# A change to a kernel

A Trainium2 kernel in raw Bass. Each change is traced through the code before it is run; then its result is given, and at the end why.

## The inputs

From the reference program:

~~~python
kernel_name = 'mk_conv_preact_d4_conv_nchw16_832dc0'
~~~

The reference program's inputs, by name, type and shape:

~~~text
x: float32 [8, 16, 512, 512]
L0_conv_w: float32 [16]
L0_conv_b: float32 [1]
L1_conv_w_real: float32 [16, 16, 3, 3]
L1_conv_w_imag: float32 [16, 16, 3, 3]
L1_conv_b_real: float32 [16]
L1_conv_b_imag: float32 [16]
L2_conv_weight_int8: float32 [16, 16, 3, 3]
L2_conv_scale_weight: float32 [16]
L2_conv_bias: float32 [16]
L3_conv_weight: float32 [16, 16, 3, 3]
~~~

## The kernel

This version passes the check below. Parts that the changes do not touch are left out, as marked.

~~~python
import concourse.bass as bass
from concourse import mybir
from contextlib import ExitStack
import numpy as np
C, H, W = 16, 512, 512
BANDS = 8
J = H // BANDS
P = 128
ITEMS = J + 1
HALF = W // 2
NQ = W // 8
NE = HALF // 2 + 1
NO = HALF // 2
# ... lines 14 to 91 left out
def wait_alone(eng, sem, value, passed):
    eng.wait_ge(sem, value)
    eng.sem_inc(passed, 1)
def program(nc, x, w0, b0, w1r, w1i, b1r, b1i, w2, sw2, b2, w3, out):
# ... lines 96 to 99 left out
    B = x.shape[0]
    consts = {k: nc.inline_tensor(v, name="c_" + k).ap() for k, v in tables().items()}
    gscr = nc.dram_tensor("row_weights", (ITEMS, P, GW), f16, kind="Internal").ap()
    x2s = nc.dram_tensor("after_layer1", (B, H, C, W), f32, kind="Internal").ap()
    ctx = ExitStack()
    with ctx:
# ... lines 106 to 109 left out
        def sem(name, c=ctx):
            return c.enter_context(nc.semaphore(name))
        saved = sb("saved", [P, B, 3])
        ident = sb("ident", [P, P])
        chain = sem("dve_chain")
        links = [0]
        passed = sem("passed")
# ... lines 117 to 123 left out
        with ExitStack() as p1:
# ... lines 125 to 136 left out
            inv_even = sb("inv_even", [P, 2, 2, HALF], f16, p1)
            inv_odd = sb("inv_odd", [P, 2, 2, HALF], f16, p1)
# ... lines 139 to 145 left out
            setup_in = sem("setup_in", p1)
            loaded = sem("loaded", p1)
            def image_view(b):
                return x[b].rearrange("c (s j) w -> (c s) j w", s=BANDS)
            with ExitStack() as p0:
# ... lines 151 to 163 left out
                edge = sb("edge", [P, 4, 3, 3, C], f32, p0)
# ... lines 165 to 168 left out
                masks_ready = sem("masks_ready", p0)
                comp_ready = sem("comp_ready", p0)
                hi_ready = sem("hi_ready", p0)
                lo_ready = sem("lo_ready", p0)
                edge_ready = sem("edge_ready", p0)
                stored = [sem(f"rows_stored{k}", p0) for k in range(2)]
                edge_stored = sem("edge_stored", p0)
# ... lines 176 to 187 left out
                with nc.Block() as block:
                    @block.sync
                    def _(sp):
                        for dst, src in loads:
                            sp.dma_start(whole(dst), src).then_inc(setup_in, 16)
                        for src, dst in ((w1r, vr), (w1i, vi), (w0, mix0c)):
                            flat = whole(dst) if len(dst.shape) == 2 else whole(dst).rearrange("p a b o -> p (a b o)")
                            sp.dma_start(flat, src.unsqueeze(1).broadcast_to([C, BANDS, flat.shape[1]])).then_inc(setup_in, 16)
                        for dst, src in ((bre, b1r), (bim, b1i)):
                            sp.dma_start(whole(dst), src.rearrange("(c a) -> c a", a=1).unsqueeze(1).broadcast_to([C, BANDS, 1])).then_inc(setup_in, 16)
# ... lines 198 to 211 left out
                    def _(act):
                        act.wait_ge(setup_in, n_setup)
                        for c in range(J // 4):
                            if c:
                                act.wait_ge(loaded, 16 * c)
                            act.dma_start(Xf[:, 4 * c:4 * c + 4], image_view(0)[:, 4 * c:4 * c + 4]).then_inc(loaded, 16)
                    @block.vector
                    def _(dve):
# ... lines 220 to 225 left out
                        link(nc.vector.tensor_tensor(mix0[:, :].rearrange("p (o s) -> p o s", s=BANDS),
                                                     mix0c[:, :].unsqueeze(2).broadcast_to([P, C, BANDS]),
                                                     bandmask[:, :].unsqueeze(1).broadcast_to([P, C, BANDS]), ALU.mult))
# ... lines 229 to 236 left out
                        def put(dst, k, src, sign):
                            link(nc.vector.tensor_scalar(dst[:, :, k], src, float(sign), None, ALU.mult))
# ... lines 239 to 244 left out
                        for e, (a, re, im, sr, si) in enumerate(((0, vr, vi, 1, 1), (0, vi, vr, -1, 1),
                                                                 (2, vr, vi, 1, 1), (2, vi, vr, 1, -1))):
                            for k, src, sign in ((0, im[:, a], -si), (1, re[:, a], sr), (2, im[:, a], si)):
                                link(nc.vector.tensor_scalar(edge[:, e, :, k], src, float(sign), None, ALU.mult))
                        for e in range(4):
                            dst = edgef if e == 0 else edget
                            link(nc.vector.tensor_tensor(dst[:, :].rearrange("p (x s) -> p x s", s=BANDS),
                                                         edge[:, e].rearrange("p a b o -> p (a b o)").unsqueeze(2).broadcast_to([P, 144, BANDS]),
                                                         edgemask[:, e].unsqueeze(1).broadcast_to([P, 144, BANDS]), ALU.mult))
# ... lines 254 to 293 left out
            with ExitStack() as pm:
# ... lines 295 to 323 left out
                sumw = sb("sumw", [P, 2, C, BANDS], f32, pm)
# ... lines 325 to 343 left out
                def s_(n):
                    return sem(n, pm)
# ... lines 346 to 368 left out
                def _(sp):
                    for k in range(4):
                        sp.sem_inc(stored[k], 16)
                    def row_weights(b, u, k):
                        if isinstance(u, int) and u < 4:
# ... lines 374 to 378 left out
                    def store(b, j, k, n):
                        wait_alone(sp, stored[k], (b * (J // 4) + n + 1) * 16, passed)
                        sp.wait_ge(z_free, b * ITEMS + j + 2)
                        sp.dma_start(x2s[b].rearrange("(s j) c w -> j c s w", s=BANDS)[j], Xf[:, j]).then_inc(stored[k], 16)
                    def load(b, c, more):
                        wait_alone(sp, loaded, (b * (J // 4) + c) * 16, passed)
                        wait_alone(sp, tile_stats, (b - 1) * J + c * 4 + 4, passed)
                        if more:
                            sp.dma_start(Xf[:, bass.ds(c * 4, 4)], image_view(b)[:, bass.ds(c * 4, 4)]).then_inc(loaded, 16)
                        else:
                            sp.sem_inc(loaded, 16)
                    def group(b, g, c, weights, more, skip_load=False):
# ... lines 391 to 395 left out
                        if not skip_load:
                            load(b + 1, g * 4 + c - 1, more)
                    def image(b, more):
                        for u in range(4):
                            row_weights(b, u, u)
                        for c in range(4):
                            group(b, 0, c, True, more, c == 0)
                        with sp.Fori(1, J // 16 - 1) as g:
                            for c in range(4):
                                group(b, g, c, True, more)
                        for c in range(4):
                            group(b, J // 16 - 1, c, c < 3, more)
                        for k in range(4):
                            wait_alone(sp, stored[k], (b * (J // 4) + J // 4 + 1) * 16, passed)
                        load(b + 1, J // 4 - 1, more)
# ... lines 411 to 415 left out
                def _(pool):
# ... lines 417 to 422 left out
                    def sum_weights(b, j, k, first):
                        if not first:
# ... lines 425 to 450 left out
                def _(act):
# ... lines 452 to 455 left out
                    def squares(b, j, k):
                        act.wait_ge(x1_done, b * J + j + 1)
                        act.wait_ge(sq_done, b * J + j + 1)
                        nc.scalar.activation(unused[:, (k + 2) % 4], Xf[:, j], ACT.Square, bias=mean_x[:, 1:2],
                                             accum_out=sq1[:, bass.ds(j, 1)]).then_inc(sq_done, 1)
                    def normal(b, u, k):
                        if isinstance(u, int) and u == 0:
# ... lines 463 to 467 left out
                    def step(b, i, k, on):
# ... lines 469 to 474 left out
                        if on(1):
                            act.wait_ge(f_done, b * ITEMS + i)
                            scale = (EDGE_XH_SCALE / F_SCALE if isinstance(i, int) and i == 1
# ... lines 478 to 482 left out
                        if on(2):
                            act.wait_ge(yt_done, b * ITEMS + i - 1)
                            scale = (EDGE_Y_SCALE / (EDGE_XH_SCALE * G_SCALE) if isinstance(i, int) and i == 2
# ... lines 486 to 494 left out
                        if isinstance(i, int) and i == 3:
# ... lines 496 to 525 left out
                def _(pe):
# ... lines 527 to 531 left out
                    def mix(b, half, j, k):
                        if half == 0:
                            pe.wait_ge(y_free, b * J + j + 1)
                        elif not (isinstance(j, int) and j < 4):
# ... lines 536 to 538 left out
                        nc.tensor.matmul(pM[:, k], mix0s[:, :], Xf[:, j], start=True, stop=True).then_inc(y_done, 1)
                    def row_sums(b, j, k, first, last):
                        pe.wait_ge(x1_done, b * J + j + 1)
# ... lines 542 to 548 stand in the diff
                    def step(b, i, k4, on):
                        k, o = k4 % 2, (k4 + 1) % 2
                        q = b * ITEMS
                        if on(0):
                            pe.wait_ge(fold_ready, q + i + 1)
                            if not (isinstance(i, int) and i == 0):
# ... lines 555 to 558 left out
                        if on(1):
# ... lines 560 to 563 left out
                            spectrum = pF[:, 0, 0:2 * NE].rearrange("p (a m) -> p a m", m=NE)
                            for dst, tab, chunks in ((spectrum[:, :, 0:NE:2], fwd_even0, (0,)),
                                                     (spectrum[:, :, 1:NE:2], fwd_even1, (1,)),
# ... lines 567 to 573 stand in the diff
                                pe.wait_ge(xh_lo, q + i - 1)
                            s = (k4 + 2) % 4
                            if isinstance(i, int):
# ... lines 577 to 584 left out
                            odd = {r: 2 * NE + r * (NO + 1) for r in range(2)}
                            for col, terms in ((0, ((0, odd, 0), (1, even, 0), (2, odd, 1))),
                                               (2 * P, ((0, even, 0), (1, odd, 1), (2, even, 1)))):
                                n = 0
                                for d, part, off in terms:
                                    for r in range(2):
                                        a = part[r] + off
                                        g0 = d * GB + (P if r == 0 else 0)
# ... lines 593 to 599 stand in the diff
                            for n, (d, a, g0, h) in enumerate(terms):
                                g1 = h * 3 * GB + d * GB + g0
                                m = nc.tensor.matmul(pY[:, 1, 0:2], gw[:, s, g1:g1 + P], xh[:, k, :, a],
                                                     start=n == 0, stop=n == 5)
                            m.then_inc(yt_done, 1)
                        if on(3):
                            edge = isinstance(i, int) and i == 3
                            if not on(2):
                                pe.wait_ge(yt_lo, q + i - 2)
                            if not edge:
                                pe.wait_ge(z_free, q + i - 3)
                                s = (k4 + 1) % 4
# ... lines 612 to 621 stand in the diff
                        g = groups["g"]
                        return g if k4 >= 2 else g - 1
                    pe.wait_ge(pads_ready, 2)
# ... lines 625 to 654 left out
                def _(dve):
# ... lines 656 to 670 left out
                    def x1_tile(b, j, k):
                        dve.wait_ge(leaky_done, b * J + j + 1)
                        nc.vector.scalar_tensor_tensor(out=Xf[:, j], in0=pM[:, k], scalar=k0[:, :], in1=Xf[:, j],
                                                       op0=ALU.add, op1=ALU.add,
                                                       accum_out=sum1[:, bass.ds(j, 1)]).then_inc(x1_done, 1)
                    def next_stats(b, n, k, c):
                        if k == 0:
                            dve.wait_ge(loaded, ((b + 1) * (J // 4) + c + 1) * 16)
                        nc.vector.bn_stats(stats_x[:, n], Xf[:, n])
                    def step(link, b, i, k, on):
# ... lines 681 to 685 left out
                        if on(1):
                            dve.wait_ge(xh_hi, q + i)
                            scale = (EDGE_XH_SCALE / F_SCALE if isinstance(i, int) and i == 1
                                     else XH_SCALE / (X_SCALE * F_SCALE))
                            def odd(h):
# ... lines 691 to 693 left out
                            nc.vector.scalar_tensor_tensor(out=odd(1), in0=pF[:, 1, 0:2 * NO].rearrange("p (t m) -> p t m", t=2),
                                                           scalar=scale, in1=odd(0), op0=ALU.mult,
                                                           op1=ALU.subtract).then_inc(xh_lo, 1)
                        if on(2):
                            dve.wait_ge(yt_hi, q + i - 1)
                            scale = (EDGE_Y_SCALE / (EDGE_XH_SCALE * G_SCALE) if isinstance(i, int) and i == 2
# ... lines 700 to 707 left out
                        if on(3) and isinstance(i, int) and i == 3:
# ... lines 709 to 716 left out
                        elif on(3):
# ... lines 718 to 728 left out
                            nc.vector.tensor_reduce(tmax[:, bass.ds(j, 1)], Xf[:, j], AX, ALU.max)
                            nc.vector.tensor_reduce(tmin[:, bass.ds(j, 1)], Xf[:, j], AX, ALU.min).then_inc(tile_stats, 1)
                    N_IMAGE = 176
                    dve.wait_ge(pads_ready, 2)
                    for c in range(AHEAD):
                        dve.wait_ge(loaded, (c + 1) * 16)
                        for j in range(4 * c, 4 * c + 4):
                            nc.vector.bn_stats(stats_x[:, j], Xf[:, j])
                    with dve.Fori(0, B) as b:
                        base = b * N_IMAGE + links[0]
                        link = Chain(base)
                        for c in range(AHEAD, J // 4):
                            dve.wait_ge(loaded, (b * (J // 4) + c + 1) * 16)
# ... lines 742 to 744 left out
                        dve.sem_inc(passed, 1)
# ... lines 746 to 755 left out
                        dve.sem_inc(passed, 1)
                        with dve.Fori(0, J // 4) as g:
                            for k in range(4):
                                j = g * 4 + k
                                dve.wait_ge(y_done, b * 2 * J + j + 1)
                                nc.vector.tensor_reduce(tmax[:, bass.ds(j, 1)], pM[:, k], AX, ALU.max)
                                nc.vector.tensor_reduce(tmin[:, bass.ds(j, 1)], pM[:, k], AX, ALU.min).then_inc(y_free, 1)
# ... lines 763 to 766 left out
                        link(nc.vector.tensor_reduce(ext_row[:, :], pS[0:2, 0:P].rearrange("p (c s) -> p c s", s=BANDS), AX, ALU.max))
                        nc.vector.tensor_copy(ext_rows[:, :].rearrange("p (c s) -> p c s", s=BANDS),
                                              ext_row[:, :].unsqueeze(2).broadcast_to([2, C, BANDS])).then_inc(small_in, 1)
# ... lines 770 to 796 left out
                        wait_alone(dve, x1_done, (b + 1) * J, passed)
# ... lines 798 to 800 left out
                        wait_alone(dve, sq_done, (b + 1) * J + 4, passed)
# ... lines 802 to 813 left out
                        dve.sem_inc(passed, 1)
# ... lines 815 to 827 left out
                        wait_alone(dve, tile_stats, (b + 1) * J, passed)
# ... lines 829 to 841 left out
        RING = 8
        LAG = 4
        OUT = 5
        with ExitStack() as p2:
            X = sb("X2", [P, J, W], f32, p2)
            gmean2 = sb("gmean2", [P, P], f32, p2)
            perm = sb("perm", [P, P], f32, p2)
            ones = sb("ones", [1, P], f32, p2)
            half_pow = sb("half_pow2", [P, 1], f32, p2)
            taps2 = sb("taps2", [P, 3, P], f16, p2)
            halo2 = sb("halo2", [96, P], f16, p2)
            taps3 = sb("taps3", [P, 3, 2, P], f16, p2)
            halo3 = sb("halo3", [96, 3, P], f16, p2)
            bias2 = sb("bias2", [P, 1], f32, p2)
            wscale2 = sb("wscale2", [P, 1], f32, p2)
            oscale2 = sb("oscale2", [P, 1], f32, p2)
            per_chan = sb("per_chan", [P, B, 3], f32, p2)
            qscale = sb("qscale", [P, B], f32, p2)
            qbias = sb("qbias", [P, B], f32, p2)
            amax = sb("amax", [P, 2], f32, p2)
            arow = sb("arow", [1, 2], f32, p2)
# ... lines 863 to 874 stand in the diff
                tapmask = sb("tapmask", [P, 3, BANDS], f32, p0)
                acc = sb("acc", [P, 3, P], f32, p0)
                tmp = sb("tmp", [P, 3, P], f32, p0)
# ... lines 878 to 881 left out
                in_ = sem("setup2_in", p0)
                zeroed = sem("zeroed", p0)
                to_pe = sem("setup2_to_pe", p0)
                from_pe = sem("setup2_from_pe", p0)
                with nc.Block() as block:
                    @block.sync
                    def _(sp):
                        n = 0
                        def load(dst, src):
                            nonlocal n
                            n += 16
                            sp.dma_start(dst, src).then_inc(in_, 16)
                        load(gmean2[:, :], consts["gmean2"])
                        load(perm[:, :], consts["perm"])
                        load(tapmask[:, :, :], consts["tapmask"])
                        for dst, src in ((w2c, w2), (w3c, w3)):
                            load(dst[:, :].rearrange("p b a o -> p (b a o)"),
                                 src.rearrange("c b a o -> c (b a o)").unsqueeze(0).broadcast_to([BANDS, C, 144]))
                        for dst, src in ((bias2, b2), (wscale2, sw2)):
                            load(dst[:, :], src.rearrange("(c a) -> c a", a=1).unsqueeze(0).broadcast_to([BANDS, C, 1]))
                        load(hi_rows[:, :], consts["hi_rows"])
                        sp.wait_ge(zeroed, 1)
                        load(hs2[0:3 * C, 0:C], w2[:, :, 0])
                        load(hs2[3 * C:6 * C, P - C:P], w2[:, :, 2])
                        for d in range(3):
                            load(hs3[0:3 * C, d, 0:C], w3[:, d, 0].unsqueeze(1).broadcast_to([C, 3, C]))
                            load(hs3[3 * C:6 * C, d, P - C:P], w3[:, d, 2].unsqueeze(1).broadcast_to([C, 3, C]))
                        sp.wait_ge(in_, n)
                        sp.sem_inc(in_, 1)
                    n_in = 16 * (3 + 4 + 1 + 8) + 1
# ... lines 912 to 922 stand in the diff
                        nc.vector.memset(hs2[:, :], 0.0)
                        nc.vector.memset(hs3[:, :, :], 0.0)
# ... lines 925 to 928 left out
                        for w, hi, lo in ((w2c, taps2[:, :, :], None), (w3c, taps3[:, :, 0, :], taps3[:, :, 1, :])):
                            for d in range(3):
                                for a in range(3):
                                    dst = acc if a == 0 else tmp
                                    link(nc.vector.tensor_tensor(dst[:, d].rearrange("p (s o) -> p s o", o=C),
                                                                 w[:, d, a].unsqueeze(1).broadcast_to([P, BANDS, C]),
                                                                 tapmask[:, a].unsqueeze(2).broadcast_to([P, BANDS, C]), ALU.mult))
                                    if a:
                                        link(nc.vector.tensor_tensor(acc[:, d], acc[:, d], tmp[:, d], ALU.add))
                            if lo is not None:
                                link(nc.vector.tensor_scalar(acc[:, :], acc[:, :], W_SCALE, None, ALU.mult))
                            link(nc.vector.tensor_copy(hi, acc[:, :]))
                            if lo is not None:
# ... lines 942 to 973 left out
            with ExitStack() as pm:
# ... lines 975 to 992 left out
                def s_(n):
                    return sem(n, pm)
# ... lines 995 to 1008 left out
                def on2(i):
                    return lambda n: 0 <= i - n < J
                def on3(i):
                    return lambda n: (0 <= i - n < NORM3) if n == 0 else (1 <= i - n <= J)
                @block.sync
# ... lines 1014 to 1022 stand in the diff
                        above, below = (k + 1) % RING, (k - 1) % RING
                        def taps(rows):
                            return bass.AP(tensor=rows.tensor, offset=rows.offset, ap=[[RING * (W + 2), C], [1, 3], [1, W]])
                        if on(-1) and on(0):
                            sp.dma_start(qhalo[0:3 * C, above], taps(q[P - C:P, k, 0:W])).then_inc(qhalo_in[above], 16)
                        if isinstance(i, int) and i == 0:
# ... lines 1029 to 1038 left out
                        if on(1):
                            sp.dma_start(xhalo[3 * C:6 * C, below], xs[0:C, k]).then_inc(xhalo_in[below], 16)
                    def store(b, v, k):
# ... lines 1042 to 1055 stand in the diff
                        with sp.Fori(1, J // RING - 1) as g:
                            for k in range(RING):
                                halos2(b, g * RING + k, k, lambda n: True)
                        for i in range(J - RING, J + 1):
                            halos2(b, i, i % RING, on2(i))
                        def chunk_of(g, k):
# ... lines 1062 to 1076 stand in the diff
                    image(B - 1, False)
                    for k in range(4):
                        sp.wait_ge(out_stored[k], (B * J // 4 + 1) * 16)
                @block.gpsimd
                def _(pool):
# ... lines 1082 to 1090 left out
                    with pool.Fori(0, B) as b:
                        pool.wait_ge(var_ready, b + 1)
                        nc.gpsimd.tensor_tensor(rstd[:, :], var[:, 1:2], half_pow[:, :], ALU.pow).then_inc(rstd_done, 1)
                        with pool.Fori(0, NORM3 // 2) as g:
                            for k in range(2):
# ... lines 1096 to 1108 stand in the diff
                                                 scale=qscale[:, bass.ds(b, 1)]).then_inc(scaled_ready, 1)
                        if on(OUT + 1):
                            j = i - OUT - 1
                            act.wait_ge(sq3_done, b * J + j + 1)
                            act.wait_ge(x3_ready, b * J + j + 1)
                            nc.scalar.activation(unused[:, (k - OUT - 1) % 4], X[:, j], ACT.Square, bias=bias2[:, :],
                                                 accum_out=sq3[:, bass.ds(j, 1)]).then_inc(sq3_done, 1)
                    def add_bias(t):
                        nc.scalar.activation(X[:, t], X[:, t], ACT.Identity, bias=bias2[:, :]).then_inc(bias_added, 1)
                    def step3(b, i, k, on):
                        if on(0):
                            if not (isinstance(i, int) and (i == 0 or i + 1 >= J)):
                                add_bias(i + 1)
                            if not (isinstance(i, int) and i < 2):
                                wait_alone(act, lo_ready, b * NORM3 + i - 1, passed)
                            t = i % J if isinstance(i, int) else i
                            if not (isinstance(i, int) and i >= J):
                                wait_alone(act, bias_added, b * J + t + 1, passed)
                            nc.scalar.activation(xn[:, k % 2, 1:W + 1], X[:, t], ACT.Identity, bias=bs3[:, :],
                                                 scale=rs3[:, :]).then_inc(xn_ready, 1)
                        t = i - 1
                        if not isinstance(t, int) or 0 <= t < NORM3:
                            act.wait_ge(pads3_ready, b * NORM3 + t + 1)
                            if not (isinstance(t, int) and t < RING):
                                act.wait_ge(conv3_done, b * J + t - (RING - 1))
                            nc.scalar.activation(xs[:, (k - 1) % RING, 0:3:2], xn[:, (k - 1) % 2].unsqueeze(1).broadcast_to([P, 2, W + 2]),
# ... lines 1135 to 1147 stand in the diff
                        for i in range(RING + 1):
                            step3(b, i, i % RING, on3(i))
                        for i in range(RING + 1, 2 * RING):
                            step3(b, i, i % RING, on3(i))
                        with act.Fori(2, J // RING - 1) as g:
                            for k in range(RING):
                                step3(b, g * RING + k, k, lambda n: True)
                        for i in range(J - RING, NORM3 + 1):
                            step3(b, i, i % RING, on3(i))
                @block.tensor
                def _(pe):
                    pe.sem_inc(conv2_done, CONV2_CREDIT)
                    def step2(b, i, k, on, g):
                        if on(LAG):
                            v, slot = i - LAG, (k - LAG) % RING
                            pe.wait_ge(qhalo_in[slot], (b * (J // RING) + g + (k - LAG) // RING + 1) * 32)
                            pe.wait_ge(q_ready, b * J + v + 1)
                            if not (isinstance(v, int) and v < 4):
                                pe.wait_ge(x3_ready, b * J + v - 3)
                            bank = pC[:, slot % 4]
                            for d in range(3):
                                nc.tensor.matmul(bank, taps2[:, d], q[:, slot, d:d + W], start=d == 0, stop=False)
                            nc.tensor.matmul(bank, halo2[:, :], qhalo[:, slot], start=False, stop=True).then_inc(conv2_done, 1)
                    def step3(b, i, k, on, g):
                        if on(LAG):
                            v, slot = i - LAG, (k - LAG) % RING
                            pe.wait_ge(xhalo_in[slot], (b * (J // RING) + g + (k - LAG - 1) // RING + 1) * 32)
                            pe.wait_ge(lo_ready, b * NORM3 + v + 1)
                            if not (isinstance(v, int) and v < 5):
                                pe.wait_ge(x4_ready, b * J + v - 4)
                            bank = pC[:, slot % 4]
                            for d in range(3):
                                for n, (wh, h) in enumerate(((0, 0), (0, 1), (1, 0))):
                                    nc.tensor.matmul(bank, taps3[:, d, wh], xs[:, slot, h, d:d + W], start=d == 0 and n == 0, stop=False)
                            for d in range(3):
                                m = nc.tensor.matmul(bank, halo3[:, d], xhalo[:, slot, d:d + W], start=False, stop=d == 2)
                            m.then_inc(conv3_done, 1)
                    with pe.Fori(0, B) as b:
                        for i in range(RING):
                            step2(b, i, i, on2(i), i // RING)
                        with pe.Fori(1, J // RING - 1) as g:
                            for k in range(RING):
                                step2(b, g * RING + k, k, lambda n: True, g)
                        for i in range(J - RING, J + LAG):
                            step2(b, i, i % RING, on2(i), i // RING)
                        pe.wait_ge(stats_in, b + 1)
                        nc.tensor.matmul(pS[:, 0:2], gmean2[:, :], mv[:, :], start=True, stop=True).then_inc(stats_out, 1)
                        for i in range(RING + 1):
                            step3(b, i, i % RING, on3(i), i // RING)
                        for i in range(RING + 1, 2 * RING):
                            step3(b, i, i % RING, on3(i), i // RING)
                        with pe.Fori(2, J // RING - 1) as g:
                            for k in range(RING):
                                step3(b, g * RING + k, k, lambda n: True, g)
                        for i in range(J - RING, J + LAG + 1):
                            step3(b, i, i % RING, on3(i), i // RING)
                @block.vector
                def _(dve):
                    N_IMAGE = 7
                    def step2(b, i, k, on):
                        if on(0):
                            dve.wait_ge(scaled_ready, b * J + i + 1)
                            nc.vector.tensor_scalar(xn[:, k % 2, 0:W], scaled[:, k % 4], 127.0, -127.0, ALU.min,
                                                    ALU.max).then_inc(clipped, 1)
                        if on(OUT):
                            j = i - OUT
                            dve.wait_ge(conv2_done, b * J + j + 1 + CONV2_CREDIT)
                            nc.vector.scalar_tensor_tensor(out=X[:, j], in0=pC[:, (k - OUT) % 4], scalar=oscale2[:, :], in1=X[:, j],
                                                           op0=ALU.mult, op1=ALU.add,
                                                           accum_out=sum3[:, bass.ds(j, 1)]).then_inc(x3_ready, 1)
                        if on(0):
                            dve.wait_ge(clipped, b * J + i + 1)
                            dve.wait_ge(conv2_done, b * J + i + 1)
                            nc.vector.tensor_scalar(q[:, k, 1:W + 1], xn[:, k % 2, 0:W], MAGIC, -MAGIC, ALU.add,
                                                    ALU.add).then_inc(q_ready, 1)
                    def step3(b, i, k, on, g):
                        t = i - 1
                        if not isinstance(t, int) or 0 <= t < NORM3:
                            dve.wait_ge(hi_ready, b * NORM3 + t + 1)
                            nc.vector.tensor_tensor(xs[:, (k - 1) % RING, 1], xn[:, (k - 1) % 2], xs[:, (k - 1) % RING, 0],
                                                    ALU.subtract).then_inc(lo_ready, 1)
                        if on(OUT):
                            v = i - OUT
                            tile = v % J if isinstance(v, int) else v
                            dve.wait_ge(conv3_done, b * J + v)
                            dve.wait_ge(out_stored[(k - OUT) % 4], (b * (J // 4) + g * 2 + (k - OUT - 1) // 4 + 1) * 16)
                            nc.vector.scalar_tensor_tensor(out=result[:, (k - OUT) % 4], in0=pC[:, (k - OUT) % 4], scalar=OUT_SCALE3,
                                                           in1=X[:, tile], op0=ALU.mult, op1=ALU.add).then_inc(x4_ready, 1)
                    dve.wait_ge(pads_ready, 3)
                    with dve.Fori(0, B) as b:
                        base = b * N_IMAGE + links[0]
                        link = Chain(base)
                        for i in range(RING):
                            step2(b, i, i, on2(i))
                        with dve.Fori(1, J // RING - 1) as g:
                            for k in range(RING):
                                step2(b, g * RING + k, k, lambda n: True)
                        for i in range(J - RING, J + OUT):
                            step2(b, i, i % RING, on2(i))
                        wait_alone(dve, x3_ready, (b + 1) * J, passed)
                        link(nc.vector.tensor_reduce(mv[:, 0:1], sum3[:, :], AX, ALU.add))
                        wait_alone(dve, sq3_done, (b + 1) * J + 4, passed)
# ... lines 1250 to 1263 left out
                        for i in range(2 * RING):
                            step3(b, i, i % RING, on3(i), i // RING)
                        with dve.Fori(2, J // RING - 1) as g:
                            for k in range(RING):
                                step3(b, g * RING + k, k, lambda n: True, g)
                        for i in range(J - RING, J + OUT + 1):
                            step3(b, i, i % RING, on3(i), i // RING)
# ... lines 1271 to 1304 left out
~~~

## The check

Each version is built for the chip and then run in the instruction-level simulator with its race detector on. The run must end, and the outputs must be finite and agree with the reference within bounds. A version can fail by a data race, a semaphore race, a deadlock, NaN or inf, wrong values, a read of memory that it has not written, or a refusal by the build. The simulator fills memory that was never written with NaN and refuses most reads of bytes that still belong to an earlier tile.

## Change 1, to the kernel above

~~~diff
--- before.py
+++ after.py
@@ -542,7 +542,7 @@
                         pe.wait_ge(sumw_ready, b * J + j + 1)
                         nc.tensor.matmul(pE[:, :], sumw[:, k].rearrange("p c s -> p (c s)"), Xf[:, j],
                                          start=first, stop=last).then_inc(sum_done, 1)
-                    def three(dst, left, right, group, first=False, last=False):
+                    def three(dst, left, right, first=False, last=False):
                         for n, (p, q) in enumerate(((0, 0), (0, 1), (1, 0))):
                             m = nc.tensor.matmul(dst, left(p), right(q), start=first and n == 0, stop=last and n == 2)
                         return m
@@ -567,7 +567,7 @@
                                                      (pF[:, 1, 0:2 * NO], fwd_odd, (2, 3))):
                                 for n, c in enumerate(chunks):
                                     m = three(dst, lambda h, c=c: xt[:, o, h, c * P:(c + 1) * P],
-                                              lambda h, n=n: tab[:, n, h], None, n == 0, c == chunks[-1])
+                                              lambda h, n=n: tab[:, n, h], n == 0, c == chunks[-1])
                             m.then_inc(f_done, 1)
                         if on(2):
                             if not on(1):
@@ -593,7 +593,7 @@
                                         m = three(pY[:, 0, col:col + 2 * P],
                                                   lambda h, a=a: xh[:, k, h, a:a + P],
                                                   lambda h, g0=g0: gw[:, s, h * 3 * GB + g0:h * 3 * GB + g0 + 2 * P],
-                                                  None, n == 0, n == 5)
+                                                  n == 0, n == 5)
                                         n += 1
                             terms = [(d, a, g0, h) for d, a, g0 in ((0, odd[0] + P, P), (0, odd[1] + P, 0), (1, even[0] + P, P))
                                      for h in range(2)]
@@ -612,10 +612,10 @@
                                 nc.tensor.matmul(pZ[:, :], back[:, s], edge_back[:, :], start=True, stop=False)
                             for c in range(2):
                                 three(pZ[:, 0:HALF], lambda h, c=c: yt[:, o, h, c * P:(c + 1) * P],
-                                      lambda h, c=c: inv_even[:, c, h], None, edge and c == 0, False)
+                                      lambda h, c=c: inv_even[:, c, h], edge and c == 0, False)
                             for c in range(2):
                                 m = three(pZ[:, HALF:W], lambda h, c=c: yt[:, o, h, (c + 2) * P:(c + 3) * P],
-                                          lambda h, c=c: inv_odd[:, c, h], None, False, c == 1)
+                                          lambda h, c=c: inv_odd[:, c, h], False, c == 1)
                             m.then_inc(z_done, 1)
                     groups = {}
                     def i_group(i, k4):
@@ -863,12 +863,10 @@
             qstep = sb("qstep", [P, 2], f32, p2)
             pS = ps("pS2", [P, W], p2)
             pC = ps("pC", [P, 4, W], p2)
-            loaded = [sem("even_loaded", p2), sem("odd_loaded", p2)]
-            first_loaded = sem("first_loaded", p2)
-            CHUNKS = [J // 8 - 1, J // 8]
-            def load_chunk(engine, b, c, done):
+            loaded = [sem(f"loaded2_{k}", p2) for k in range(2)]
+            def load_chunk(engine, b, c, k):
                 engine.dma_start(X[:, bass.ds(c * 4, 4)],
-                                 x2s[b].rearrange("(j s) c w -> (s c) j w", s=BANDS)[:, bass.ds(c * 4, 4)]).then_inc(done, 16)
+                                 x2s[b].rearrange("(j s) c w -> (s c) j w", s=BANDS)[:, bass.ds(c * 4, 4)]).then_inc(loaded[k], 16)
             with ExitStack() as p0:
                 w2c = sb("w2c", [P, 3, 3, C], f32, p0)
                 w3c = sb("w3c", [P, 3, 3, C], f32, p0)
@@ -912,11 +910,8 @@
                     @block.scalar
                     def _(act):
                         act.wait_ge(in_, n_in)
-                        load_chunk(act, 0, 0, first_loaded)
-                        for c in range(1, J // 4):
-                            if c > 2:
-                                act.wait_ge(loaded[c % 2], 16 * ((c - 1) // 2))
-                            load_chunk(act, 0, c, loaded[c % 2])
+                        for c in range(J // 4):
+                            load_chunk(act, 0, c, c % 2)
                     @block.vector
                     def _(dve):
                         link = Chain(links[0])
@@ -1014,9 +1009,8 @@
                 def _(sp):
                     for k in range(4):
                         sp.sem_inc(out_stored[k], 16)
-                    def load(b, c, k, before):
-                        wait_alone(sp, loaded[k], (b * CHUNKS[k] + before) * 16, passed)
-                        load_chunk(sp, b, c, loaded[k])
+                    def load(b, c, k):
+                        load_chunk(sp, b, c, k)
                     def halos2(b, i, k, on):
                         if on(0):
                             sp.wait_ge(q_ready, b * J + i + 1)
@@ -1042,14 +1036,13 @@
                         t = 0 if isinstance(v, int) and v == J else v
                         wait_alone(sp, x4_ready, b * J + v, passed)
                         sp.dma_start(out[b].rearrange("c (j s) w -> j s c w", s=BANDS)[t], result[:, k]).then_inc(out_stored[k], 16)
-                    def step3(b, i, k, on, more, g, chunk=None):
+                    def step3(b, i, k, on, more, chunk=None):
                         if on(0):
                             halos3(b, i, k, on)
                         if on(OUT):
                             store(b, i - OUT, (k - OUT) % 4)
                             if more and chunk is not None:
-                                odd = 0 if k == (OUT + 3) % RING else 1
-                                load(b + 1, chunk, odd, g - 2 + odd)
+                                load(b + 1, chunk, 0 if k == (OUT + 3) % RING else 1)
                     def image(b, more):
                         for i in range(RING):
                             halos2(b, i, i, on2(i))
@@ -1062,15 +1055,15 @@
                             return g * 2 + (k - OUT - 3) // 4 if (k - OUT) % 4 == 3 else None
                         for i in range(2 * RING):
                             c = chunk_of(i // RING, i % RING)
-                            step3(b, i, i % RING, on3(i), more, i // RING, c if c and c > 0 else None)
+                            step3(b, i, i % RING, on3(i), more, c if c and c > 0 else None)
                         with sp.Fori(2, J // RING - 1) as g:
                             for k in range(RING):
-                                step3(b, g * RING + k, k, lambda n: True, more, g, chunk_of(g, k))
+                                step3(b, g * RING + k, k, lambda n: True, more, chunk_of(g, k))
                         for i in range(J - RING, J + OUT + 1):
                             c = chunk_of(i // RING, i % RING)
-                            step3(b, i, i % RING, on3(i), more, i // RING, c if c is None or c < J // 4 else None)
+                            step3(b, i, i % RING, on3(i), more, c if c is None or c < J // 4 else None)
                         if more:
-                            load_chunk(sp, b + 1, 0, first_loaded)
+                            load(b + 1, 0, 0)
                     if B > 1:
                         with sp.Fori(0, B - 1) as b:
                             image(b, True)
@@ -1096,13 +1089,8 @@
                                 circular(b, g * 2 + k, k)
                 @block.scalar
                 def _(act):
-                    def step2(b, i, k, on, g):
+                    def step2(b, i, k, on):
                         if on(0):
-                            if isinstance(i, int) and i == 0:
-                                act.wait_ge(first_loaded, (b + 1) * 16)
-                            elif k % 4 == 0:
-                                odd = k // 4
-                                wait_alone(act, loaded[odd], (b * CHUNKS[odd] + g + odd) * 16, passed)
                             if not (isinstance(i, int) and i < 4):
                                 wait_alone(act, q_ready, b * J + i - 3, passed)
                             nc.scalar.activation(scaled[:, k % 4], X[:, i], ACT.Identity, bias=qbias[:, bass.ds(b, 1)],
@@ -1135,13 +1123,15 @@
                                                  ACT.Copy).then_inc(hi_ready, 1)
                     act.sem_inc(sq3_done, 4)
                     with act.Fori(0, B) as b:
+                        for k in range(2):
+                            act.wait_ge(loaded[k], (b + 1) * (J // 8) * 16)
                         for i in range(RING):
-                            step2(b, i, i, on2(i), 0)
+                            step2(b, i, i, on2(i))
                         with act.Fori(1, J // RING - 1) as g:
                             for k in range(RING):
-                                step2(b, g * RING + k, k, lambda n: True, g)
+                                step2(b, g * RING + k, k, lambda n: True)
                         for i in range(J - RING, J + OUT + 1):
-                            step2(b, i, i % RING, on2(i), i // RING)
+                            step2(b, i, i % RING, on2(i))
                         add_bias(0)
                         add_bias(1)
                         act.wait_ge(norm3_ready, b + 1)
~~~

### Trace

1. The hunks in order.
 - `three` loses its unused parameter `group`. Five printed calls drop the `None`. Banks concerned: pF, pY, pZ.
 - Phase 2 semaphores: `even_loaded`, `odd_loaded`, `first_loaded` and `CHUNKS` go. `loaded2_0` and `loaded2_1` come. `load_chunk` takes k and increments `loaded[k]`.
 - Setup of phase 2 on the scalar engine: 16 chunk loads are issued with no wait between them.
 - `load` on sync loses its `wait_alone` on `loaded[k]`.
 - `step3` on sync loses g. The chunk index and parity choice stay.
 - Chunk 0 of the next image now goes through `load(b + 1, 0, 0)`.
 - Scalar `step2` loses g and the per-chunk waits. Two waits of `(b + 1) * (J // 8) * 16` now stand at the head of each image.

2. `three`. Old call: `three(dst, left, right, None, n == 0, c == chunks[-1])`; new call: five positional arguments against `def three(dst, left, right, first=False, last=False)`. first is n == 0 as before and last is unchanged. The pY call passes `n == 0, n == 5`. The pZ calls pass `edge and c == 0, False` and `False, c == 1`. The body never read `group`. Each matmul therefore gets the same start and stop flags. Lines 555-558, 560-563 and 577-584 are left out, so whether they call `three` cannot be seen; every printed call matches.

3. Counts from the setup. J = 64, so `for c in range(J // 4)` gives c = 0..15, with k = c % 2. Even chunks 0,2,...,14 are 8 DMAs; odd chunks 1,3,...,15 are 8 DMAs. Each semaphore gains 8 * 16 = 128. The head wait at b = 0 is 1 * 8 * 16 = 128 on each. The values agree.

4. Can that wait pass before all data has landed? The Trainium skill's DMA page warns that two DMAs in flight on one semaphore let an intermediate value be filled by the early engines of a later DMA. Here the value waited for is the total of all eight DMAs issued so far on that semaphore. Reaching 128 needs every one of the 128 unit increments, provided no ninth DMA can add early. The old code needed its fence `act.wait_ge(loaded[c % 2], 16 * ((c - 1) // 2))` because it waited at intermediate values such as 16 and 32. Those intermediate waits went with the fence: a search of the scalar, vector, tensor and sync code printed for phase 2 finds no other wait on `loaded`. What remains is whether a load of the next image can come early.

5. Next-image loads on sync, image b = 0 with B > 1. `chunk_of(g, k)` is not None for (k - 5) % 4 == 3, so k = 0 or 4.
 - k = 0 gives 2g + (0 - 8)//4 = 2g - 2; k = 4 gives 2g - 1.
 - i = 0: -2, i = 4: -1, i = 8: 0; all become None by `c if c and c > 0`.
 - i = 12: g = 1, chunk 1, k = 4, so semaphore 1.
 - Fori g = 2..6: chunks 2,3 up to 10,11. The even chunk sits at k = 0 = (OUT + 3) % 8, semaphore 0.
 - Middle trip g = 4: chunks 6 (semaphore 0) and 7 (semaphore 1).
 - i = 56: 12; i = 60: 13; i = 64: g = 8, 14; i = 68: 15, all below 16.
 - Afterwards `load(b + 1, 0, 0)`: chunk 0 on semaphore 0.
 Semaphore 0 gets chunks 2,4,...,14 and 0: 8 DMAs. Semaphore 1 gets 1,3,...,15: 8 DMAs. Totals reach 256, and the head wait at b = 1 is 2 * 128 = 256. All sixteen loads are needed, so chunk 0 being last does not matter.

6. Could one of these increments meet the wait of image 0? The first, chunk 1 at i = 12, stands after `store(b, 7, ...)` with `wait_alone(sp, x4_ready, b * J + v, passed)`, v = 7. The increment of x4_ready comes on vector after `dve.wait_ge(conv3_done, ...)`; conv3 waits `lo_ready`; lo follows `hi_ready`, which scalar issues in `step3`, after its head waits on both `loaded` values. The next image's increments are thus ordered after the wait of the current image has passed. At image b the same chain holds with b * J added. The suspicion of a semaphore race closes on that `x4_ready` wait.

7. Different queues fill the semaphores: scalar's for image 0, sync's for later images. At the time sync begins, the 128 of each are complete by step 6. No mixture is in flight. Two sync DMAs on one semaphore can be in flight, as with the taps pairs of `qhalo_in`, which the tensor engine awaits in whole 32s. That wait too takes a full sum, and the reason for correctness here stays the exact total of step 4.

8. Overwriting X. The removed wait in `load` only told that the earlier load on that semaphore had completed. Does anything else protect the tiles? Chunk 1 writes tiles 4..7 after x4_ready >= 7; the seventh x4 is v = 7, reading `X[:, tile]` with tile = 7. Chunk 15 writes 60..63 at i = 68 after v = 63, tile 63. Chunk 0 writes tiles 0..3 after i = 69, v = 64, which is tile 0 through v % J. Scalar's normal reads of tiles 4..7 precede the x4 results through xn, hi, lo and conv3. The extra circular reads of tiles 0 and 1 at i >= 64 come before v = 64 likewise: conv3 for v = 64 waits lo_ready b * NORM3 + 65. NORM3's definition is left out, but scalar reads for t beyond 65 would need NORM3 > 66. On the printed `on3`, v stops at J = 64, whose taps need rows to 65 at most. The ordering of these reads was carried by x4_ready before and still is. Writes of different chunks are disjoint, so lack of order among the DMAs does no harm.

9. Does the b = 0 load need the old waits against earlier bytes? All 16 write distinct X tiles after `act.wait_ge(in_, n_in)`, just as chunks 0, 1 and 2 did without fence. Sources are x2s rows, whose stores sync awaited by `(b * (J // 4) + J // 4 + 1) * 16` before phase 1 ended. Each DMA has 512 runs of 2 KiB over 16 engines, far below 65,535 per engine.

10. Readers of X after the change. Scalar's first read is `X[:, 0]`, after both head waits. Vector reads `X[:, j]` as in1 at i = j + 5, or in the tail after scaled_ready has reached b * J + 64; its `dve.wait_ge(scaled_ready, b * J + i + 1)` follows scalar's activation, hence both waits. The square reads follow x3_ready. All tiles, not merely the current chunk, are covered by the head waits, which is stronger than before.

11. Deadlock? Scalar at b + 1 waits for sixteen loads. Sync issues them during image b, depending on x4_ready of b; vector's x4 needs out_stored from stores already issued by sync. Scalar needs no b + 1 work for image b. The last image runs with more = False and issues none, and scalar has no further wait. No cycle arises.

12. Names. `load_chunk(act, 0, c, c % 2)` and `load_chunk(sp, b, c, k)` match the new signature. `step2(b, i, i, on2(i))` matches four parameters on scalar; tensor keeps its own five-parameter version. sync `step3` calls drop g, and the definition does too. No printed line still uses CHUNKS or first_loaded. One semaphore fewer is allocated, and SBUF is unchanged.

13. Weighing. The riskiest new access is the unfenced group of eight DMAs per semaphore. It is closed by `act.wait_ge(loaded[k], (b + 1) * (J // 8) * 16)`, an exact total, with x4_ready keeping later increments out. No fault follows from the printed lines; overlap is lost, not correctness. Residual doubt lies in left-out uses of `three` and in the detector's view of grouped increments. The forecast is a pass.

Verdict before the run: it passes the check (chance of passing: 90 in 100).

### Result

The version passed the check.

## Why change 1 passed

A near version failed with a semaphore race:

~~~text
SemaphoreRace: Activation (I-6998) waits for semaphore $155 odd_loaded >= 16, which can be met by Activation (I-5527) (incremented it to 16) and also by Activation (I-5541) (incremented it to 128): on hardware the wait may pass after either.
~~~

From that version to this one (the hunks that bear on the fault; 7 others are left out):

~~~diff
--- before.py
+++ after.py
@@ -864,10 +864,8 @@
             pS = ps("pS2", [P, W], p2)
             pC = ps("pC", [P, 4, W], p2)
-            loaded = [sem("even_loaded", p2), sem("odd_loaded", p2)]
-            first_loaded = sem("first_loaded", p2)
-            CHUNKS = [J // 8 - 1, J // 8]
-            def load_chunk(engine, b, c, done):
+            loaded = [sem(f"loaded2_{k}", p2) for k in range(2)]
+            def load_chunk(engine, b, c, k):
                 engine.dma_start(X[:, bass.ds(c * 4, 4)],
-                                 x2s[b].rearrange("(j s) c w -> (s c) j w", s=BANDS)[:, bass.ds(c * 4, 4)]).then_inc(done, 16)
+                                 x2s[b].rearrange("(j s) c w -> (s c) j w", s=BANDS)[:, bass.ds(c * 4, 4)]).then_inc(loaded[k], 16)
             with ExitStack() as p0:
                 w2c = sb("w2c", [P, 3, 3, C], f32, p0)
@@ -913,7 +911,6 @@
                     def _(act):
                         act.wait_ge(in_, n_in)
-                        load_chunk(act, 0, 0, first_loaded)
-                        for c in range(1, J // 4):
-                            load_chunk(act, 0, c, loaded[c % 2])
+                        for c in range(J // 4):
+                            load_chunk(act, 0, c, c % 2)
                     @block.vector
                     def _(dve):
@@ -1013,7 +1010,6 @@
                     for k in range(4):
                         sp.sem_inc(out_stored[k], 16)
-                    def load(b, c, k, before):
-                        wait_alone(sp, loaded[k], (b * CHUNKS[k] + before) * 16, passed)
-                        load_chunk(sp, b, c, loaded[k])
+                    def load(b, c, k):
+                        load_chunk(sp, b, c, k)
                     def halos2(b, i, k, on):
                         if on(0):
@@ -1095,11 +1090,6 @@
                 @block.scalar
                 def _(act):
-                    def step2(b, i, k, on, g):
+                    def step2(b, i, k, on):
                         if on(0):
-                            if isinstance(i, int) and i == 0:
-                                act.wait_ge(first_loaded, (b + 1) * 16)
-                            elif k % 4 == 0:
-                                odd = k // 4
-                                wait_alone(act, loaded[odd], (b * CHUNKS[odd] + g + odd) * 16, passed)
                             if not (isinstance(i, int) and i < 4):
                                 wait_alone(act, q_ready, b * J + i - 3, passed)
@@ -1134,11 +1124,13 @@
                     act.sem_inc(sq3_done, 4)
                     with act.Fori(0, B) as b:
+                        for k in range(2):
+                            act.wait_ge(loaded[k], (b + 1) * (J // 8) * 16)
                         for i in range(RING):
-                            step2(b, i, i, on2(i), 0)
+                            step2(b, i, i, on2(i))
                         with act.Fori(1, J // RING - 1) as g:
                             for k in range(RING):
-                                step2(b, g * RING + k, k, lambda n: True, g)
+                                step2(b, g * RING + k, k, lambda n: True)
                         for i in range(J - RING, J + OUT + 1):
-                            step2(b, i, i % RING, on2(i), i // RING)
+                            step2(b, i, i % RING, on2(i))
                         add_bias(0)
                         add_bias(1)
~~~

The place most easily broken is the unfenced setup loop. `load_chunk(act, 0, c, c % 2)` puts eight DMAs, 8 * 16 = 128, on each semaphore with nothing between them. It holds because scalar waits only for the complete total, `act.wait_ge(loaded[k], (b + 1) * (J // 8) * 16)`, which is 128 at b = 0. No partial set of DMAs can supply that.

The next image's loads could still add early. They follow `wait_alone(sp, x4_ready, b * J + v, passed)`, and x4 descends from scalar work placed after the head waits, so the current wait has already passed.

The near version issued the same unfenced loads but waited per chunk, at `(b * CHUNKS[odd] + g + odd) * 16`, which gives 16 for the first odd chunk. Its message says `odd_loaded >= 16` can be met by I-5527, which incremented it to 16, and by I-5541, to 128: two of the eight odd loads. In the earlier passing kernel `act.wait_ge(loaded[c % 2], 16 * ((c - 1) // 2))` protected those waits.

The rule is in the message and in the Trainium skill's DMA page: with several DMAs in flight on one semaphore, an intermediate value does not show which data landed. A chip run of either version was not run.

The trace in hindsight. The forecast was right. Steps 4 and 6 decided it: an exact total, with later increments held behind `x4_ready`. Step 1 is false in "Five printed calls drop the `None`"; four do: one for pF, one for pY, two for pZ. Steps 2 and 8 rested in part on left-out lines. The pass settles, for the simulator, the doubts on other calls of `three` and on grouped increments.

To carry over. When fences between DMAs that share a semaphore are removed, check that every wait on it asks for the sum of all DMAs up to the end of its batch, and that some other wait keeps the next batch from starting before that wait has passed or the increments it counts have all come.
